# A change to a kernel

A Trainium2 kernel in raw Bass for eight cores. Each change is traced through the code before it is run; then its result is given, and at the end why.

## The inputs

From the reference program:

~~~python
kernel_name = 'mk_sandwich_d1_jaxref_1024_2e4949'
def setup_inputs(seed: int = 0):
    np.random.seed(seed)
    _w = jnp.asarray
    def _L0_attn_setup():
        import jax, jax.numpy as jnp
        import numpy as np
        HID, H, B, T = (1024, 16, 4, 2048)
        D = HID // H
        BETA_MIN, BETA_MAX, EPS = (0.8, 0.999, 1e-06)
        def _rope_cache(T, D):
            inv_freq = 1.0 / 10000.0 ** (jnp.arange(0, D, 2, dtype=jnp.float32) / D)
            t = jnp.arange(T, dtype=jnp.float32)
            freqs = t[:, None] * inv_freq[None, :]
            emb = jnp.concatenate([freqs, freqs], axis=-1)
            return (jnp.cos(emb)[None, :, None, :], jnp.sin(emb)[None, :, None, :])
        def _apply_rope(u, cos, sin):
            u1, u2 = jnp.split(u, 2, axis=-1)
            rot = jnp.concatenate([-u2, u1], axis=-1)
            return u * cos + rot * sin
        def _phi(u):
            return jax.nn.elu(u) + 1.0
        key = jax.random.key(seed)
        ks = jax.random.split(key, 8)
        s = 1.0 / np.sqrt(HID)
        x = jax.random.normal(ks[0], (B, T, HID), dtype=jnp.float32)
        Wq = jax.random.normal(ks[1], (HID, HID), dtype=jnp.float32) * s
        Wk = jax.random.normal(ks[2], (HID, HID), dtype=jnp.float32) * s
        Wv = jax.random.normal(ks[3], (HID, HID), dtype=jnp.float32) * s
        Wb = jax.random.normal(ks[4], (H, HID), dtype=jnp.float32) * s
        bb = jnp.full((H,), float(np.log(0.95 / 0.05)), dtype=jnp.float32)
        Wo = jax.random.normal(ks[5], (HID, HID), dtype=jnp.float32) * s
        bo = jnp.zeros((HID,), dtype=jnp.float32)
        scale = jnp.ones((HID,), dtype=jnp.float32)
        return {'x': x, 'Wq': Wq, 'Wk': Wk, 'Wv': Wv, 'Wb': Wb, 'bb': bb, 'Wo': Wo, 'bo': bo, 'scale': scale}
    _L0_attn_in = _L0_attn_setup()
    def _L0_ffn_setup():
        import jax, jax.numpy as jnp
        import numpy as np
        DIM = 1024
        HIDDEN = 3072
        SCALE = 1.0 / 127.0
        def _dequant(w_int, dtype):
            return w_int.astype(dtype) * jnp.asarray(SCALE, dtype)
        key = jax.random.key(seed)
        k_x, k_g, k_u, k_d = jax.random.split(key, 4)
        x = jax.random.normal(k_x, (4, 2048, DIM), dtype=jnp.float32)
        w_gate = jax.random.randint(k_g, (HIDDEN, DIM), -127, 128, dtype=jnp.int32)
        w_up = jax.random.randint(k_u, (HIDDEN, DIM), -127, 128, dtype=jnp.int32)
        w_down = jax.random.randint(k_d, (DIM, HIDDEN), -127, 128, dtype=jnp.int32)
        return {'x': x, 'w_gate': w_gate, 'w_up': w_up, 'w_down': w_down}
    _L0_ffn_in = _L0_ffn_setup()
    _d = {
        "L0_attn_x": _L0_attn_in["x"],
        "L0_attn_Wq": _L0_attn_in["Wq"],
        "L0_attn_Wk": _L0_attn_in["Wk"],
        "L0_attn_Wv": _L0_attn_in["Wv"],
        "L0_attn_Wb": _L0_attn_in["Wb"],
        "L0_attn_bb": _L0_attn_in["bb"],
        "L0_attn_Wo": _L0_attn_in["Wo"],
        "L0_attn_bo": _L0_attn_in["bo"],
        "L0_attn_scale": _L0_attn_in["scale"],
        "L0_ffn_w_gate": _L0_ffn_in["w_gate"],
        "L0_ffn_w_up": _L0_ffn_in["w_up"],
        "L0_ffn_w_down": _L0_ffn_in["w_down"],
    }
    _x0 = _d["L0_attn_x"]
    _d["L0_attn_x"] = jax.random.normal(jax.random.fold_in(jax.random.key(seed), 1), (32, 2048, 1024), dtype=_x0.dtype)
    del _x0
    return _d
~~~

## The kernel

This version passes the check below. Parts that the changes do not touch are left out, as marked.

~~~python
import math
import numpy as np
from contextlib import ExitStack
import concourse.bass as bass
import concourse.mybir as mybir
F32 = mybir.dt.float32
BF16 = mybir.dt.bfloat16
F32R = mybir.dt.float32r
I8 = mybir.dt.int8
AF = mybir.ActivationFunctionType
ALU = mybir.AluOpType
AX = mybir.AxisListType
H, D = 16, 64
# ... lines 14 to 20 left out
SPLIT = 128
FIRST, LAST = 8320, 229375
def build_core_program(n_seq=4, tiles_per_seq=4):
# ... lines 24 to 55 left out
    def sem(name):
        return ctx.enter_context(nc.semaphore(name))
    def sems(name, n):
        return [sem(f"{name}{i}") for i in range(n)]
    HM = sbt("hm", [128, 12288])
    XN1 = sbt("xn1T", [128, 2, 8, TILE], F32R)
    XN2T = sbt("xn2T", [128, 2, 8, TILE], BF16)
    QB = sbt("qb", [128, 4, HID])
    KB = sbt("kb", [128, 4, HID])
    VB = sbt("vb", [128, 4, HID])
# ... lines 66 to 79 left out
    utri_r = sbt("utri_s", [128, 128], F32R)
    iden = sbt("iden_s", [128, 128])
    wbt = sbt("wbt", [128, 8, 2, 16], F32R)
    bbt = sbt("bbt", [16, 1])
    bt_ln = sbt("bt_ln", [128, 4, 16])
    bt_P = sbt("bt_P", [128, 4, 16])
    bt_Pi = sbt("bt_Pi", [128, 4, 16])
    bt_PC = sbt("bt_PC", [128, 4, 16])
    den_s = sbt("den_s", [128, 16])
    cpool = sbt("cpool", [128, 8])
    st1 = sbt("st1", [128, 2, 3, 4])
    s1 = sbt("s1", [128, 4, 4])
    sN = sbt("sN", [128, 9, 4])
    c3s = sbt("c3s", [128, 2, 4])
    s4 = sbt("s4", [128, 6, 4])
    ps = ctx.enter_context(nc.psum_tensor("ps", [128, 8, 512], F32))
    utri = utri_r[:].bitcast(F32)
    ones = utri[:, 127:128].broadcast_to([128, 128])
    c_lneps = cpool[:, 0:1]
    c_rmseps = cpool[:, 1:2]
    c_mhalf = cpool[:, 2:3]
    c_mone = cpool[:, 3:4]
    c_invh = cpool[:, 4:5]
    c_s127 = cpool[:, 5:6]
    c_minvh = cpool[:, 6:7]
    const_ld, ln_ld, wb_ld = sem("const_ld"), sem("ln_ld"), sem("wb_ld")
    cs_ld, sc_ld = sem("cs_ld"), sem("sc_ld")
    gu_st, dn_st = sem("gu_st"), sem("dn_st")
    ring_ld = sems("ring_ld", 4)
    xn_ld, xa_ld, x1_st, x1_ld, o_st = (
        sems("xn_ld", 4), sems("xa_ld", 4), sems("x1_st", 4), sems("x1_ld", 4), sems("o_st", 4))
    z_add = sem("z_add")
    x2T_ld = sem("x2T_ld")
    p_ring, p_qkv, p_cum = sem("p_ring"), sem("p_qkv"), sem("p_cum")
    p_kT, p_dS, p_kcz, p_qT, p_sc, p_av = (
        sem("p_kT"), sem("p_dS"), sem("p_kcz"), sem("p_qT"), sem("p_sc"), sem("p_av"))
    p_x1T, p_beta, p_g, p_wo, p_f = (
# ... lines 117 to 123 stand in the diff
        sem("a_n"), sem("a_x2"), sem("a_sil"), sem("a_f"), sem("a_ln4"))
    v_set, v_wb, v_ln1, v_x1, v_beta = (
        sem("v_set"), sem("v_wb"), sem("v_ln1"), sem("v_x1"), sem("v_beta"))
    v_Pi, v_rq, v_rk, v_s0 = sem("v_Pi"), sem("v_rq"), sem("v_rk"), sem("v_s0")
    v_den, v_mask, v_av, v_st = sem("v_den"), sem("v_mask"), sem("v_av"), sem("v_st")
    v_h, v_n, v_x2, v_hm, v_f, v_ln4 = (
        sem("v_h"), sem("v_n"), sem("v_x2"), sem("v_hm"), sem("v_f"), sem("v_ln4"))
    NSET = 9
    NCONST = 3
    def four(ap):
        return ap.rearrange("p (j n) -> p j n", j=4)
    def banks2(b):
        return ps[:, b:b + 2, :].rearrange("p b n -> p (b n)")
    def heads(buf):
        return buf[:].rearrange("p c (h e) -> p c h e", e=D)
    HMb = HM[:].bitcast(BF16).rearrange("p (m u n) -> p m u n", u=2, n=TILE)
    QHL = QB[:].rearrange("p c f -> p (c f)").bitcast(BF16).rearrange(
        "p (c u f) -> p c u f", c=4, u=2)
    JUNK = HM[:, 11264:12288].bitcast(BF16).rearrange("p (i n) -> p i n", i=2)
    JUNKN = AT[:].rearrange("p h n -> p (h n)").bitcast(BF16).rearrange("p (i n) -> p i n", i=4)
    COS = HM[:, 8192:8320].rearrange("p (c e) -> p c e", c=4)
    SIN = HM[:, 8320:8448].rearrange("p (c e) -> p c e", c=4)
    scale_f = SIL[:].rearrange("p i n -> p (i n)")
    RAW = RING[:].rearrange("p s n -> p (s n)").bitcast(F32).rearrange(
        "p (s k n) -> p s k n", s=4, k=2)
    WGU = RING[:].rearrange("p s (w k n) -> p s w k n", w=2, k=8)
    WD = RING[:].rearrange("p s (r n) -> p s r n", r=2)
    qv, kv = heads(QB), heads(KB)
    xch = xd.rearrange("(t c p) f -> t c p f", c=4, p=128)
    och = outd.rearrange("(t c p) f -> t c p f", c=4, p=128)
    def g_base(t):
        return 32 + 68 * t if t >= 0 else 0
    def g_qkv(t, j, kg):
        return g_base(t) + 4 * j + kg
    def g_gu(t, m):
        return g_base(t) + (24 if t + 1 < NT else 0) + m
    def g_wo(t, half, kg):
        return g_base(t) + (48 if t >= 0 else 24) + 4 * half + kg
# ... lines 162 to 198 left out
                    load(g_dn(t, i), wdb_d[i])
    def gpsimd_program(eng):
        def load_xn(n):
            for c in range(4):
                if n >= 3:
                    eng.wait_ge(o_st[c], (n - 2) * DMA)
                elif n == 2:
                    eng.wait_ge(x1_st[c], DMA)
                    eng.wait_ge(v_n, 14 + c + 1)
                    eng.wait_ge(a_n, 12 + c + 1)
                elif n == 1:
                    eng.wait_ge(p_x1T, 2 * c + 2)
                eng.dma_start(out=XS[:, c, :], in_=xch[n, c]).then_inc(xn_ld[c], DMA)
        def store_x1(t):
            for c in range(4):
                eng.wait_ge(v_n, 18 * t + 7 + c + 1)
                eng.dma_start(out=x1_d[t % 2, c], in_=XS[:, c, :]).then_inc(x1_st[c], DMA)
        def load_x1(t, last):
            for c in range(4):
                if last:
                    eng.wait_ge(o_st[c], t * DMA)
                else:
                    eng.wait_ge(x1_st[c], (t + 2) * DMA)
                    eng.wait_ge(v_n, 18 * (t + 1) + 14 + c + 1)
                    eng.wait_ge(a_n, 18 * (t + 1) + 12 + c + 1)
                eng.dma_start(out=XS[:, c, :], in_=x1_d[t % 2, c]).then_inc(x1_ld[c], DMA)
        def store_out(t):
            for c in range(4):
                eng.wait_ge(v_ln4, 9 * t + 5 + c + 1)
                eng.dma_start(out=och[t, c], in_=XS[:, c, :]).then_inc(o_st[c], DMA)
        def add_z(a, c):
            if a % TPS == 0 and c == 0:
                return
            eng.wait_ge(v_den, 28 * a + 7 * c)
            eng.wait_ge(p_kT, 8 * a + 2 * c + 2)
            eng.wait_ge(p_dS, 8 * a + 2 * c + 2)
            eng.dma_start(out=KB[0:1, c, :], in_=RS[127:128, :], accum_op=ALU.add
# ... lines 236 to 242 stand in the diff
            eng.dma_start(out=COS, in_=cos_d[:, ti:ti + 4, :]).then_inc(cs_ld, DMA)
            eng.dma_start(out=SIN, in_=sin_d[:, ti:ti + 4, :]).then_inc(cs_ld, DMA)
        def load_scale(a):
            if a:
                eng.wait_ge(v_hm, 72 * a)
            eng.dma_start(out=scale_f, in_=sc_d[:, :]).then_inc(sc_ld, DMA)
        def load_xa(a):
            for c in range(4):
                if a + 1 < NT:
                    eng.wait_ge(p_x1T, 8 * (a + 1) + 2 * c + 2)
                else:
                    eng.wait_ge(o_st[c], (a - 1) * DMA)
                eng.dma_start(out=XS[:, c, :], in_=xch[a, c]).then_inc(xa_ld[c], DMA)
        def cast_gu(part):
            for m in range(6 * part, 6 * part + 6):
                eng.dma_start(out=wgub_d[m], in_=wgu_d[m]).then_inc(gu_st, DMA)
        def cast_dn(part):
            for i in range(3 * part, 3 * part + 3):
                eng.dma_start(out=wdb_d[i], in_=wd_d[i]).then_inc(dn_st, DMA)
        load_xn(0)
        load_cs(0)
        load_xn(1)
        eng.wait_ge(v_w, 16)
        cast_gu(0)
        for t in range(-1, NT):
            if t >= 0:
                store_x1(t)
            if t >= 1:
                load_x1(t - 1, False)
            if t >= 0 and t + 1 < NT:
                load_cs(t + 1)
            if t >= 1:
                store_out(t - 1)
            if t >= 0 and t + 2 < NT:
                load_xn(t + 2)
            if t + 1 < NT:
                for c in range(4):
# ... lines 280 to 292 left out
    def tensor_program(eng):
        def ring_wait(g):
            eng.wait_ge(ring_ld[g % 4], (g // 4 + 1) * DMA)
        def transposes(src, b0, done):
            for half in range(2):
                for j in range(4):
                    f = half * 4 + j
                    tr = eng.transpose(ps[:, b0 + half, j * 128:(j + 1) * 128],
                                       src[:, f * 128:(f + 1) * 128], iden[:])
                tr.then_inc(done, 1)
# ... lines 303 to 318 left out
        def qkv_bank_free(a, j, c):
            if j:
                prev = [a_q, a_q, a_k, a_k, a_v][j - 1]
# ... lines 322 to 334 left out
            eng.wait_ge(a_beta, 3 * a + 3)
            if a == 1:
                eng.wait_ge(v_h, 12)
            if a >= 2:
                eng.wait_ge(a_f, 4 * (a - 2) + 3)
            bl = bt_ln[:].rearrange("p c h -> p (c h)")
            eng.matmul(ps[:, 4, 0:64], utri, bl, start=True, stop=True)
            eng.matmul(ps[:, 4, 64:128], ones, bl, start=True, stop=True).then_inc(p_cum, 1)
        def gate_up(t, m):
            g, b = g_gu(t, m), 4 + 2 * (m % 2)
            ring_wait(g)
            if m == 0:
                eng.wait_ge(x2T_ld, 8 * (t + 1) * DMA)
                if t == 0:
                    eng.wait_ge(v_h, 12)
                else:
                    eng.wait_ge(a_f, 4 * t)
                    eng.wait_ge(v_f, 4 * t)
                if t + 1 < NT:
                    eng.wait_ge(a_P, 2 * (t + 1) + 2)
            if m >= 2:
                eng.wait_ge(a_sil, 24 * t + m - 1)
            for k in range(8):
                for u in range(2):
                    mm = eng.matmul(ps[:, b, :], WGU[:, g % 4, 0, k, :], XN2T[:, u, k, :],
                                    start=(k + u == 0), stop=(k == 7 and u == 1))
            mm.then_inc(p_g, 1)
            if m >= 2:
                eng.wait_ge(v_hm, 72 * t + 3 * (m - 2) + 1)
            for k in range(8):
                for u in range(2):
                    mm = eng.matmul(ps[:, b + 1, :], WGU[:, g % 4, 1, k, :], XN2T[:, u, k, :],
                                    start=(k + u == 0), stop=(k == 7 and u == 1))
            mm.then_inc(p_ring, 1)
        def kT(a, c):
            if c:
                eng.wait_ge(v_mask, 8 * a + 2 * (c - 1) + 1)
# ... lines 372 to 378 stand in the diff
            b0 = 2 if c else 0
            for h in range(16):
                rows = slice(64 * (h % 2), 64 * (h % 2) + 64)
                mm = eng.matmul(ps[rows, b0, (h // 2) * 64:(h // 2 + 1) * 64],
                                KB[:, c, h * 64:(h + 1) * 64], VB[:, c, h * 64:(h + 1) * 64],
                                start=True, stop=True, tile_position=(0, 64 * (h % 2)))
                if h >= 14:
                    mm.then_inc(p_dS, 1)
        def kcz(a, c):
            eng.wait_ge(a_kT, 8 * a + 2 * c + 2)
            eng.wait_ge(v_ks, 4 * a + c + 1)
            for hh in range(2):
                eng.matmul(ps[:, 2 + hh, :], utri_r[:], KHL32[:, 0, hh * 512:(hh + 1) * 512],
                           start=True, stop=False)
                eng.matmul(ps[:, 2 + hh, :], utri_r[:], KHL32[:, 1, hh * 512:(hh + 1) * 512],
                           start=False, stop=True).then_inc(p_kcz, 1)
        def qT(a, c):
            eng.wait_ge(v_den, 28 * a + 7 * c + 6)
            if c == 0:
                eng.wait_ge(a_dS, 8 * a + 2)
            else:
                eng.wait_ge(v_av, 8 * a + 2 * c)
                if a + 1 < NT:
                    eng.wait_ge(v_x1, 8 * (a + 1) + 2 * c)
            transposes(QB[:, c, :], 0, p_qT)
        def scores(a, c):
            eng.wait_ge(a_kT, 8 * a + 2 * c + 2)
            eng.wait_ge(a_qT, 8 * a + 2 * c + 2)
            if c < 3:
                eng.wait_ge(a_dS, 8 * a + 2 * c + 4)
            else:
                eng.wait_ge(v_den, 28 * a + 28)
            for j in range(8):
                for r in range(2):
                    rows = slice(64 * r, 64 * r + 64)
                    mm = eng.matmul(ps[:, 2 - 2 * r + j // 4, (j % 4) * 128:(j % 4 + 1) * 128],
                                    KF[rows, j, :], QF[rows, j, :], start=True, stop=True)
                    if j == 7:
                        mm.then_inc(p_sc, 1)
        def av(a, c):
# ... lines 419 to 425 left out
            for j in range(8):
                b, sl = j // 4, slice((j % 4) * 128, (j % 4 + 1) * 128)
                eng.matmul(ps[:, b, sl], S2[:, j, :], QF[:, j, :], start=(j % 4 == 0), stop=False,
                           skip_group_check=True)
            for j in range(8):
                b, sl = j // 4, slice((j % 4) * 128, (j % 4 + 1) * 128)
# ... lines 432 to 484 left out
        def wo(a):
            for half in range(2):
                for kg in range(4):
                    i = 24 + 4 * half + kg
                    eng.wait_ge(v_w, 32 * a + i + 1)
                    for c in range(4):
                        if kg == 0:
                            wo_bank_free(a, half, c)
                        for kk in range(2):
                            for u in range(2):
                                mm = eng.matmul(ps[:, 4 * half + c, :],
# ... lines 496 to 502 left out
        def wo_bank_free(a, half, c):
            t = a - 1
            if half == 0:
# ... lines 506 to 512 left out
            elif t < 0:
                if c == 0:
                    eng.wait_ge(a_P, 2 * a + 2)
# ... lines 516 to 519 left out
        def down_block(t, c, mk, g):
            for half in range(2):
                for u in range(2):
                    mm = eng.matmul(ps[:, 2 * c + half, :], HMb[:, mk, u, c * 128:(c + 1) * 128],
                                    WD[:, g % 4, mk % 2, half * 512:(half + 1) * 512],
# ... lines 525 to 581 left out
    def scalar_program(eng):
        def square(junk, src, dst):
            return eng.activation(junk, src, AF.Square, accum_out=dst)
        def weights_1(a, i):
# ... lines 586 to 593 left out
            eng.activation(w_slot(i)[:, 0], RAW[:, g % 4], AF.Identity, scale=float(SPLIT - 1)
# ... lines 595 to 605 left out
        def ln1_rstd(n):
            eng.wait_ge(v_ln1, 8 * n + 3)
            eng.activation(s1[:, 3, :], s1[:, 2, :], AF.Ln, bias=c_lneps, scale=c_minvh
                           ).then_inc(a_ln1, 1)
            eng.wait_ge(a_ln1, 10 * n + 9)
            eng.activation(st1[:, n % 2, 1, :], s1[:, 3, :], AF.Exp, scale=c_mhalf
                           ).then_inc(a_ln1, 1)
        def x1_1(n, c):
            if n >= 1 and c == 0:
                eng.wait_ge(p_ring, g_w(n - 1, 23) + 1)
            for half in range(2):
                eng.wait_ge(p_x1T, 8 * n + 2 * c + half + 1)
                eng.activation(XN1[:, 0, half * 4:half * 4 + 4, c * 128:(c + 1) * 128],
                               four(ps[:, x1_bank(n, c) + half, :]), AF.Identity,
                               scale=float(1.0 / SPLIT)).then_inc(a_x1, 1)
# ... lines 621 to 633 left out
        def beta_logits(n):
            eng.wait_ge(p_beta, 2 * n + 1)
            if n:
                eng.wait_ge(v_den, 28 * n)
            else:
                eng.wait_ge(v_wb, 2)
                eng.wait_ge(v_set, NSET)
            eng.activation(RS[0:16, 0:512], ps[0:16, 2, :], AF.Identity, bias=bbt[:, :]
                           ).then_inc(a_beta, 1)
        def beta(n):
            bl = bt_ln[:].rearrange("p c h -> p (c h)")
            eng.wait_ge(p_beta, 2 * n + 2)
            if n:
                eng.wait_ge(p_cum, n)
            eng.activation(bl, ps[:, 3, 0:64], AF.Exp, scale=c_mone).then_inc(a_beta, 1)
            eng.wait_ge(v_beta, 3 * n + 3)
            eng.activation(bl, bl, AF.Ln).then_inc(a_beta, 1)
        def evict(a, j):
            buf = [QB, KB, VB][j // 2]
            done = [a_q, a_k, a_v][j // 2]
            if j == 0 and a:
                eng.wait_ge(x2T_ld, 8 * a * DMA)
            if j == 4 and a >= 2:
                eng.wait_ge(v_ln4, 9 * (a - 1))
            for c in range(4):
                if c < 3:
                    eng.wait_ge(p_qkv, 18 * a + 3 * j + c + 1)
                else:
                    eng.wait_ge(p_ring, g_qkv(a - 1, j, 3) + 1)
                eng.activation(buf[:, c, (j % 2) * 512:(j % 2 + 1) * 512], ps[:, c, :],
                               AF.Identity).then_inc(done, 1)
        def decay(a):
            eng.wait_ge(p_cum, a + 1)
            if a:
                eng.wait_ge(v_den, 28 * a)
                eng.wait_ge(v_st, 16 * a)
            eng.activation(bt_P[:].rearrange("p c h -> p (c h)"), ps[:, 4, 0:64], AF.Exp
# ... lines 671 to 684 stand in the diff
                eng.activation(KF[:, half * 4:half * 4 + 4, :], four(ps[:, 2 + half, :]),
                               AF.Identity).then_inc(a_kT, 1)
        def keys_hi(a, c):
            if a or c:
                eng.wait_ge(z_add, z_count(a, c) * DMA)
            if c:
                eng.wait_ge(p_av, 8 * a + 2 * c)
            eng.activation(KHL32[:, 0, :], KB[:, c, :], AF.Identity).then_inc(a_ks, 1)
        def qT_evict(a, c):
            for half in range(2):
                eng.wait_ge(p_qT, 8 * a + 2 * c + half + 1)
                eng.activation(QF[:, half * 4:half * 4 + 4, :], four(ps[:, half, :]),
                               AF.Identity).then_inc(a_qT, 1)
        def dS_evict(a, c):
            b0 = 2 if c else 0
            eng.wait_ge(p_dS, 8 * a + 2 * c + 2)
            if c >= 2:
                eng.wait_ge(v_st, 16 * a + 4 * (c - 1))
            elif a:
                eng.wait_ge(v_st, 16 * a - 4 + 4 * c)
            eng.activation(DS[:, c % 2, :, :].rearrange("p j e -> p (j e)"), ps[:, b0, :],
                           AF.Identity).then_inc(a_dS, 2)
        def av_hi(a, c):
            for b in range(2):
                eng.wait_ge(p_av, 8 * a + 2 * c + b + 1)
                eng.activation(QBr[:, c, 4 * b:4 * b + 4, :], four(ps[:, b, :]), AF.Identity,
                               scale=float(1.0 / SPLIT)).then_inc(a_av, 1)
        def attention_slice(a, m):
            c = m // 5
            if m % 5 == 0 and c:
                av_hi(a, c - 1)
            if m % 5 == 0 and c < 4:
                if c == 0:
                    dS_evict(a, 0)
                kT_evict(a, c)
            if m % 5 == 1 and c < 4:
                keys_hi(a, c)
# ... lines 722 to 736 left out
        def silu(t, m):
# ... lines 738 to 741 left out
            eng.activation(SIL[:, m % 2, :], ps[:, 4 + 2 * (m % 2), :], AF.Silu, scale=c_s127
# ... lines 743 to 759 left out
        def ln4_rstd(t):
            eng.wait_ge(v_ln4, 9 * t + 3)
            eng.activation(s4[:, 4, :], s4[:, 3, :], AF.Ln, bias=c_lneps, scale=c_minvh
                           ).then_inc(a_ln4, 1)
            eng.wait_ge(a_ln4, 10 * t + 5)
            eng.activation(s4[:, 4, :], s4[:, 4, :], AF.Exp, scale=c_mhalf).then_inc(a_ln4, 1)
        def ln4_scale(t, c):
            if c == 0:
                eng.wait_ge(v_ln4, 9 * t + 5)
            eng.activation(VB[:, c, :], VB[:, c, :], AF.Identity, bias=s4[:, 5, c:c + 1],
                           scale=s4[:, 4, c:c + 1]).then_inc(a_ln4, 1)
        def norms(a):
            n, v = 18 * a, 18 * a
            for c in range(4):
                eng.wait_ge(v_h, 12 * a + 8 + c + 1)
                square(JUNKN[:, c, :], KB[:, c, :], sN[:, 0, c:c + 1]).then_inc(a_n, 1)
            eng.wait_ge(a_n, n + 4)
            eng.activation(sN[:, 1, :], sN[:, 0, :], AF.Ln, bias=c_rmseps, scale=c_invh
                           ).then_inc(a_n, 1)
            eng.wait_ge(a_n, n + 5)
            eng.activation(sN[:, 1, :], sN[:, 1, :], AF.Exp, scale=c_mhalf).then_inc(a_n, 1)
            for c in range(4):
                eng.wait_ge(v_n, v + c + 1)
                square(JUNKN[:, c, :], KB[:, c, :], sN[:, 3, c:c + 1]).then_inc(a_n, 1)
            eng.wait_ge(v_n, v + 6)
            eng.activation(sN[:, 5, :], sN[:, 4, :], AF.Ln, bias=c_lneps, scale=c_minvh
                           ).then_inc(a_n, 1)
            eng.wait_ge(a_n, n + 11)
            eng.activation(sN[:, 5, :], sN[:, 5, :], AF.Exp, scale=c_mhalf).then_inc(a_n, 1)
            for c in range(4):
                eng.wait_ge(v_n, v + 7 + c + 1)
                square(JUNKN[:, c, :], XS[:, c, :], sN[:, 3, c:c + 1]).then_inc(a_n, 1)
            eng.wait_ge(v_n, v + 14)
            eng.activation(sN[:, 8, :], sN[:, 4, :], AF.Ln, bias=c_lneps, scale=c_minvh
                           ).then_inc(a_n, 1)
            eng.wait_ge(a_n, n + 17)
            eng.activation(sN[:, 8, :], sN[:, 8, :], AF.Exp, scale=c_mhalf).then_inc(a_n, 1)
        def project(a):
            t = a - 2
            for i in range(24):
                if 1 <= i < 23:
                    weights_1(a, i + 1)
                if t >= 0:
                    if i == 0:
                        for c in range(3):
                            ln4_square(t, c)
                    if i == 1:
                        ln4_square(t, 3)
                    if i == 2:
                        ln4_rstd(t)
# ... lines 810 to 825 stand in the diff
                      ).then_inc(wb_ld, DMA)
        for dst, src in [(bbt[:, :], bb_d[:, :]), (RS[:, 128:256], u_d[:, :]),
                         (iden[:], id_d[:, :])]:
            eng.dma_start(out=dst, in_=src).then_inc(const_ld, DMA)
        eng.dma_start(out=bo_f[:], in_=bof_d[:, :]).then_inc(ln_ld, DMA)
        eng.wait_ge(v_set, NSET)
        for c in range(4):
            ln1_sums(0, c)
        ln1_rstd(0)
        for c in range(4):
            x1_1(0, c)
        beta_logits(0)
        beta(0)
        for i in range(2):
            weights_1(0, i)
        for t in range(-1, NT):
            a, n = t + 1, t + 2
            if t >= 1:
                f_evict(t - 1)
            if a < NT:
                project(a)
            elif t >= 1:
                for c in range(4):
                    ln4_square(t - 1, c)
                ln4_rstd(t - 1)
                for c in range(4):
                    ln4_scale(t - 1, c)
            for m in range(24):
                if t >= 0:
                    silu(t, m)
                if a < NT:
                    attention_slice(a, m)
                    if m in (21, 22):
                        weights_1(a, m + 3)
                if n < NT:
                    front_slice(n, m)
            if a < NT:
# ... lines 863 to 876 left out
    def vector_program(eng):
        def nvar(out, total, sq, done, n):
            eng.scalar_tensor_tensor(out, total, 1.0 / HID, total, ALU.mult, ALU.mult
                                     ).then_inc(done, 1)
            eng.wait_ge(done, n + 1)
            eng.tensor_tensor(out, out, sq, ALU.subtract).then_inc(done, 1)
        def ln1_stats(n):
            eng.wait_ge(a_ln1, 10 * n + 8)
            eng.tensor_scalar(st1[:, n % 2, 0, :], s1[:, 0, :], 1.0 / HID, None, ALU.mult
                              ).then_inc(v_ln1, 1)
            nvar(s1[:, 2, :], s1[:, 0, :], s1[:, 1, :], v_ln1, 8 * n + 1)
            eng.wait_ge(a_ln1, 10 * n + 10)
            eng.scalar_tensor_tensor(st1[:, n % 2, 2, :], st1[:, n % 2, 0, :], -1.0,
                                     st1[:, n % 2, 1, :], ALU.mult, ALU.mult).then_inc(v_ln1, 1)
        def weights_2(a, i):
            g = g_w(a, i)
            eng.wait_ge(a_w, 32 * a + i + 1)
            eng.scalar_tensor_tensor(w_slot(i)[:, 1], RAW[:, g % 4], float(SPLIT),
                                     w_slot(i)[:, 0], ALU.mult, ALU.subtract).then_inc(v_w, 1)
        def ln1_apply(n, c):
            eng.tensor_scalar(XS[:, c, :], XS[:, c, :], st1[:, n % 2, 0, c:c + 1],
                              st1[:, n % 2, 1, c:c + 1], ALU.subtract, ALU.mult
                              ).then_inc(v_ln1, 1)
        def x1_2(n, c):
            for half in range(2):
                sl = slice(half * 4, half * 4 + 4)
                eng.wait_ge(a_x1, 8 * n + 2 * c + half + 1)
                eng.scalar_tensor_tensor(XN1[:, 1, sl, c * 128:(c + 1) * 128],
                                         XN1[:, 0, sl, c * 128:(c + 1) * 128], float(1 - SPLIT),
                                         four(ps[:, x1_bank(n, c) + half, :]), ALU.mult, ALU.add
                                         ).then_inc(v_x1, 1)
        def x2_lo(a):
            for c in range(4):
                eng.wait_ge(a_x2, 4 * a + c + 1)
                eng.tensor_tensor(QHL[:, c, 1, :], KB[:, c, :], QHL[:, c, 0, :], ALU.subtract
                                  ).then_inc(v_x2, 1)
        def beta(n):
            eng.wait_ge(a_beta, 3 * n + 2)
            eng.tensor_scalar(bt_ln[:], bt_ln[:], 1.0, None, ALU.add).then_inc(v_beta, 1)
            eng.wait_ge(v_beta, 3 * n + 1)
            eng.reciprocal(bt_ln[:], bt_ln[:]).then_inc(v_beta, 1)
            eng.wait_ge(v_beta, 3 * n + 2)
            eng.tensor_scalar(bt_ln[:], bt_ln[:], 0.8, 0.999, ALU.max, ALU.min
# ... lines 920 to 932 stand in the diff
                if i < 2:
# ... lines 934 to 940 stand in the diff
                        eng.wait_ge(p_ring, g_dn(a - 2, 11) + 1)
                eng.tensor_tensor(sa, lo, cosb, ALU.mult).then_inc(done, 1)
            if step == 1:
                eng.tensor_tensor(sb, lo, sinb, ALU.mult).then_inc(done, 1)
            if step == 2:
                eng.wait_ge(done, n + 2)
                eng.tensor_tensor(lo, hi, sinb, ALU.mult).then_inc(done, 1)
            if step == 3:
                eng.wait_ge(done, n + 3)
                eng.tensor_tensor(hi, hi, cosb, ALU.mult).then_inc(done, 1)
            if step == 4:
                eng.tensor_tensor(lo, sa, lo, ALU.subtract).then_inc(done, 1)
# ... lines 953 to 961 stand in the diff
            sm = HM[:, s0 + 2048:s0 + 4096].rearrange("p (c h e) -> p c h e", c=4, e=D)
            eng.wait_ge(a_phi, 4 * a + i + 1)
            eng.scalar_tensor_tensor(buf[:, :, hs, :], buf[:, :, hs, :], 0.0, sm, ALU.max,
# ... lines 965 to 971 stand in the diff
                              ALU.mult).then_inc(v_rk, 1)
        def inverse_decay(a):
            eng.wait_ge(a_P, 2 * a + 1)
            eng.reciprocal(bt_Pi[:].rearrange("p c h -> p (c h)"),
                           bt_P[:].rearrange("p c h -> p (c h)")).then_inc(v_Pi, 1)
        def zero_state(a):
            if a % TPS == 0:
                if a:
                    eng.wait_ge(v_st, 16 * a)
                eng.memset(S2[:, :, :], 0.0).then_inc(v_s0, 1)
        def keys_lo(a, c):
            eng.wait_ge(a_ks, 4 * a + c + 1)
            eng.tensor_tensor(KHL32[:, 1, :], KB[:, c, :], KHL32[:, 0, :], ALU.subtract
                              ).then_inc(v_ks, 1)
# ... lines 986 to 992 stand in the diff
                                  QB[:, c, hh * 512:(hh + 1) * 512], ps[:, 2 + hh, :], ALU.mult
                                  ).then_inc(v_den, 1)
            eng.wait_ge(v_den, n + 2)
            eng.tensor_reduce(den_s[:, :], RS[:].rearrange("p (h e) -> p h e", e=D), AX.X, ALU.add
                              ).then_inc(v_den, 1)
            eng.wait_ge(v_den, n + 3)
            eng.scalar_tensor_tensor(den_s[:, :], bt_Pi[:, c, :], float(EPS), den_s[:, :],
                                     ALU.mult, ALU.add).then_inc(v_den, 1)
            eng.wait_ge(v_den, n + 4)
            eng.reciprocal(den_s[:, :], den_s[:, :]).then_inc(v_den, 1)
            eng.wait_ge(v_den, n + 5)
            eng.tensor_tensor(qv[:, c], qv[:, c],
                              den_s[:].unsqueeze(2).broadcast_to([128, H, D]), ALU.mult
                              ).then_inc(v_den, 1)
            eng.tensor_tensor(RS[96:128, :].rearrange("p (h e) -> p h e", e=D),
                              banks2(2)[96:128].rearrange("p (h e) -> p h e", e=D),
                              bt_P[96:128, c, :].unsqueeze(2).broadcast_to([32, H, D]), ALU.mult
                              ).then_inc(v_den, 1)
        def mask(a, c):
            for r in range(2):
                eng.wait_ge(p_sc, 8 * a + 2 * c + r + 1)
                eng.tensor_tensor(AT[:, 8 * r:8 * r + 8, :],
                                  banks2(2 - 2 * r).rearrange("p (h n) -> p h n", n=128),
                                  utri.unsqueeze(1).broadcast_to([128, 8, 128]), ALU.mult
                                  ).then_inc(v_mask, 1)
        def av_lo(a, c):
            for b in range(2):
                sl = slice(4 * b, 4 * b + 4)
                eng.wait_ge(p_av, 8 * a + 2 * c + 2)
                eng.wait_ge(a_av, 8 * a + 2 * c + b + 1)
                eng.scalar_tensor_tensor(VBr[:, c, sl, :], QBr[:, c, sl, :], float(1 - SPLIT),
                                         four(ps[:, b, :]), ALU.mult, ALU.add).then_inc(v_av, 1)
        def state(a, c):
            n = 16 * a + 4 * c
            eng.wait_ge(a_dS, 8 * a + 2 * c + 2)
            eng.wait_ge(p_av, 8 * a + 2 * c + 2)
            if c == 0:
                eng.wait_ge(v_s0, a // TPS + 1)
                eng.wait_ge(a_P, 2 * a + 2)
            pce = bt_PC[:, c, :].rearrange("p (j two) -> p j two", two=2)
            for r in range(2):
                rows, cols = slice(64 * r, 64 * r + 64), slice(64 * r, 64 * r + 64)
                eng.tensor_tensor(DS[rows, c % 2], DS[rows, c % 2], S2[rows, :, cols], ALU.add
                                  ).then_inc(v_st, 1)
            for r in range(2):
                rows, cols = slice(64 * r, 64 * r + 64), slice(64 * r, 64 * r + 64)
# ... lines 1039 to 1100 left out
        def ln4_out(t, c):
            eng.wait_ge(a_ln4, 10 * t + 6 + c + 1)
            eng.wait_ge(x1_ld[c], (t + 1) * DMA)
            eng.tensor_tensor(XS[:, c, :], VB[:, c, :], XS[:, c, :], ALU.add).then_inc(v_ln4, 1)
# ... lines 1105 to 1116 left out
        def add_output(a, half, c):
            hs = slice(half * 512, (half + 1) * 512)
            if half == 0:
                eng.wait_ge(v_h, 12 * a + c + 1)
            if c < 3:
                eng.wait_ge(p_wo, 6 * a + 3 * half + c + 1)
            else:
                eng.wait_ge(p_ring, g_w(a, 27 + 4 * half) + 1)
            eng.scalar_tensor_tensor(KB[:, c, hs], ps[:, 4 * half + c, :],
                                     st1[:, a % 2, 2, c:c + 1], KB[:, c, hs],
# ... lines 1127 to 1148 left out
            nvar(sN[:, 4, :], sN[:, 2, :], sN[:, 3, :], v_n, n + 4)
            eng.wait_ge(a_n, n + 12)
            eng.scalar_tensor_tensor(c3s[:, a % 2, :], sN[:, 2, :], 1.0 / HID, sN[:, 5, :],
                                     ALU.mult, ALU.mult).then_inc(v_n, 1)
            for c in range(4):
                eng.scalar_tensor_tensor(XS[:, c, :], KB[:, c, :], sN[:, 5, c:c + 1], XS[:, c, :],
                                         ALU.mult, ALU.add, accum_out=sN[:, 6, c:c + 1]
                                         ).then_inc(v_n, 1)
            eng.wait_ge(v_n, n + 11)
            eng.tensor_scalar(sN[:, 7, :], sN[:, 6, :], 1.0 / HID, None, ALU.mult
                              ).then_inc(v_n, 1)
            eng.wait_ge(a_n, n + 16)
            nvar(sN[:, 4, :], sN[:, 6, :], sN[:, 3, :], v_n, n + 12)
            eng.wait_ge(a_n, n + 18)
            for c in range(4):
                eng.tensor_scalar(KB[:, c, :], XS[:, c, :], sN[:, 7, c:c + 1], sN[:, 8, c:c + 1],
                                  ALU.subtract, ALU.mult).then_inc(v_n, 1)
        for i, val in enumerate([LNEPS, EPS, -0.5, -1.0, 1.0 / HID, SCALE127, -1.0 / HID]):
            eng.memset(cpool[:, i:i + 1], float(val)).then_inc(v_set, 1)
        eng.memset(cpool[:, 7:8], 0.0).then_inc(v_set, 1)
        eng.wait_ge(const_ld, NCONST * DMA)
        eng.tensor_copy(utri_r[:], RS[:, 128:256]).then_inc(v_set, 1)
        eng.wait_ge(wb_ld, DMA)
        wb32 = RS[:, 0:128].rearrange("p (k h) -> p k h", h=16)
        eng.tensor_scalar(wbt[:, :, 0, :], wb32, float(SPLIT - 1), None, ALU.mult
                          ).then_inc(v_wb, 1)
        eng.wait_ge(v_wb, 1)
        eng.scalar_tensor_tensor(wbt[:, :, 1, :], wb32, float(SPLIT), wbt[:, :, 0, :], ALU.mult,
                                 ALU.subtract).then_inc(v_wb, 1)
        eng.wait_ge(const_ld, NCONST * DMA)
        eng.tensor_copy(utri_r[:], RS[:, 128:256]).then_inc(v_set, 1)
        def project(a):
            t = a - 2
            for i in range(24):
                if 1 <= i < 23:
                    weights_2(a, i + 1)
                if t >= 0 and i == 1:
# ... lines 1186 to 1214 stand in the diff
            ln1_apply(0, c)
        for c in range(4):
            x1_2(0, c)
        beta(0)
        for i in range(2):
            weights_2(0, i)
        for t in range(-1, NT):
            a, n = t + 1, t + 2
            if t >= 1:
                f_evict(t - 1)
            if a < NT:
                project(a)
            elif t >= 1:
                ln4_var(t - 1)
                ln4_shift(t - 1)
                for c in range(4):
                    ln4_out(t - 1, c)
            for m in range(24):
                if t >= 0:
                    hm(t, m)
                if a < NT:
                    attention_slice(a, m)
                    if m in (21, 22):
                        weights_2(a, m + 3)
                if n < NT:
                    front_slice(n, m)
            if a < NT:
                residual(a)
                outputs(a)
                norms(a)
                x2_lo(a)
            if n < NT:
                for i in range(2):
                    weights_2(n, i)
        f_evict(NT - 1)
        ln4_var(NT - 1)
        ln4_shift(NT - 1)
        for c in range(4):
            ln4_out(NT - 1, c)
# ... lines 1254 to 1261 left out
def prep_weights(Wq, Wk, Wv, Wb, bb, Wo, bo, scale, w_gate, w_up, w_down):
# ... lines 1263 to 1266 left out
    out = {
# ... lines 1268 to 1273 left out
        "lnscale": np.ascontiguousarray(
            np.broadcast_to(scale.reshape(1, HID), (128, HID))),
# ... lines 1276 to 1288 left out
    inv = 1.0 / 10000.0 ** (np.arange(0, D, 2, dtype=np.float64) / D)
# ... lines 1290 to 1324 left out
~~~

## The check

Each version is built for the chip and then run in the instruction-level simulator with its race detector on. The run must end, and the outputs must be finite and agree with the reference within bounds. A version can fail by a data race, a semaphore race, a deadlock, NaN or inf, wrong values, a read of memory that it has not written, or a refusal by the build. The simulator fills memory that was never written with NaN and refuses most reads of bytes that still belong to an earlier tile.

## Change 1, to the kernel above

~~~diff
--- before.py
+++ after.py
@@ -117,7 +117,8 @@
         sem("p_x1T"), sem("p_beta"), sem("p_g"), sem("p_wo"), sem("p_f"))
     a_w, v_w = sem("a_w"), sem("v_w")
     a_ln1, a_x1, a_beta = sem("a_ln1"), sem("a_x1"), sem("a_beta")
-    a_q, a_k, a_v, a_P, a_phi = sem("a_q"), sem("a_k"), sem("a_v"), sem("a_P"), sem("a_phi")
+    a_q, a_k, a_v, a_P = sem("a_q"), sem("a_k"), sem("a_v"), sem("a_P")
+    a_neg, a_phi = sem("a_neg"), sem("a_phi")
     a_kT, a_dS, a_qT, a_av = sem("a_kT"), sem("a_dS"), sem("a_qT"), sem("a_av")
     a_ks, v_ks = sem("a_ks"), sem("v_ks")
     a_n, a_x2, a_sil, a_f, a_ln4 = (
@@ -236,7 +237,7 @@
                           ).then_inc(z_add, DMA)
         def load_cs(a):
             if a == 1:
-                eng.wait_ge(v_rk, 18)
+                eng.wait_ge(v_rk, 16)
             if a >= 2:
                 eng.wait_ge(p_ring, g_dn(a - 2, 11) + 1)
             ti = (a % TPS) * 4
@@ -372,7 +373,7 @@
             transposes(KB[:, c, :], 2, p_kT)
         def dS(a, c):
             if c == 0:
-                eng.wait_ge(v_rk, 18 * a + 18)
+                eng.wait_ge(v_rk, 16 * a + 16)
                 eng.wait_ge(a_v, 8 * a + 8)
             else:
                 eng.wait_ge(v_den, 28 * a + 7 * (c - 1) + 7)
@@ -671,14 +672,21 @@
                            ).then_inc(a_P, 1)
             eng.activation(bt_PC[:].rearrange("p c h -> p (c h)"), ps[:, 4, 64:128], AF.Exp
                            ).then_inc(a_P, 1)
-        def phi_exp(a, i):
+        def phi_neg(a, i):
             half = i % 2
             if i < 2:
-                eng.wait_ge(v_rq, 16 * a + 8 * half + 7)
+                eng.wait_ge(v_rq, 14 * a + 7 * half + 6)
             else:
-                eng.wait_ge(v_rk, 18 * a + 7 * half + 7)
+                eng.wait_ge(v_rk, 16 * a + 6 * half + 6)
+            hs = slice(8 * half, 8 * half + 8)
+            sm = HM[:, half * 4096 + 2048:half * 4096 + 4096].rearrange(
+                "p (c h e) -> p c h e", c=4, e=D)
+            eng.activation(sm, (qv if i < 2 else kv)[:, :, hs, :], AF.Relu, scale=c_mone
+                           ).then_inc(a_neg, 1)
+        def phi_exp(a, i):
+            eng.wait_ge(a_neg, 4 * a + i + 1)
             sm = HM[:, (i % 2) * 4096 + 2048:(i % 2) * 4096 + 4096]
-            eng.activation(sm, sm, AF.Exp).then_inc(a_phi, 1)
+            eng.activation(sm, sm, AF.Exp, scale=c_mone).then_inc(a_phi, 1)
         def kT_evict(a, c):
             for half in range(2):
                 eng.wait_ge(p_kT, 8 * a + 2 * c + half + 1)
@@ -810,16 +818,13 @@
                     if i in (4, 5):
                         ln4_scale(t, 2 * i - 8)
                         ln4_scale(t, 2 * i - 7)
-                if i == 8:
-                    phi_exp(a, 0)
                 if i == 12:
                     decay(a)
-                if i == 14:
-                    phi_exp(a, 1)
-                if i == 18:
-                    phi_exp(a, 2)
-                if i == 22:
-                    phi_exp(a, 3)
+                for half, first in [(0, 8), (1, 13), (2, 16), (3, 20)]:
+                    if i == first:
+                        phi_neg(a, half)
+                    if i == first + 1:
+                        phi_exp(a, half)
                 if i % 4 == 3:
                     evict(a, i // 4)
         eng.dma_start(out=RS[:, 0:128], in_=wb_d[:, :, :].rearrange("p k h -> p (k h)")
@@ -920,13 +925,12 @@
                               ).then_inc(v_beta, 1)
         def rope(a, i, step):
             buf, done = (qv, v_rq) if i < 2 else (kv, v_rk)
-            n = 16 * a + 8 * i if i < 2 else 18 * a + 7 * (i - 2)
+            n = 14 * a + 7 * i if i < 2 else 16 * a + 6 * (i - 2)
             hs = slice(8 * (i % 2), 8 * (i % 2) + 8)
             lo, hi = buf[:, :, hs, 0:32], buf[:, :, hs, 32:64]
             s0 = (i % 2) * 4096
             sa = HM[:, s0:s0 + 1024].rearrange("p (c h e) -> p c h e", c=4, e=32)
             sb = HM[:, s0 + 1024:s0 + 2048].rearrange("p (c h e) -> p c h e", c=4, e=32)
-            sm = HM[:, s0 + 2048:s0 + 4096].rearrange("p (c h e) -> p c h e", c=4, e=D)
             cosb = COS.unsqueeze(2).broadcast_to([128, 4, 8, 32])
             sinb = SIN.unsqueeze(2).broadcast_to([128, 4, 8, 32])
             if step == 0:
@@ -934,7 +938,7 @@
                     eng.wait_ge(a_q, 8 * a + 4 * i + 4)
                 else:
                     eng.wait_ge(a_k, 8 * a + 4 * (i - 2) + 4)
-                    eng.wait_ge(v_rq, 16 * a + 8 * (i - 2) + 8)
+                    eng.wait_ge(v_rq, 14 * a + 7 * (i - 2) + 7)
                 if i == 0:
                     eng.wait_ge(cs_ld, 2 * (a + 1) * DMA)
                     if a >= 2:
@@ -953,9 +957,6 @@
             if step == 5:
                 eng.wait_ge(done, n + 4)
                 eng.tensor_tensor(hi, hi, sb, ALU.add).then_inc(done, 1)
-            if step == 6:
-                eng.wait_ge(done, n + 6)
-                eng.tensor_scalar(sm, buf[:, :, hs, :], 0.0, None, ALU.min).then_inc(done, 1)
         def phi_sum(a, i, buf, done):
             hs = slice(8 * (i % 2), 8 * (i % 2) + 8)
             s0 = (i % 2) * 4096
@@ -965,7 +966,7 @@
                                      ALU.add).then_inc(done, 1)
         def k_scale(a, i):
             hs = slice(8 * (i % 2), 8 * (i % 2) + 8)
-            eng.wait_ge(v_rk, 18 * a + 2 * i + 11)
+            eng.wait_ge(v_rk, 16 * a + 2 * i + 9)
             eng.wait_ge(v_Pi, a + 1)
             eng.tensor_tensor(kv[:, :, hs, :], kv[:, :, hs, :],
                               bt_Pi[:, :, hs].unsqueeze(3).broadcast_to([128, 4, 8, D]),
@@ -986,7 +987,7 @@
         def den(a, c):
             n = 28 * a + 7 * c
             if c == 0:
-                eng.wait_ge(v_rq, 16 * a + 16)
+                eng.wait_ge(v_rq, 14 * a + 14)
             for hh in range(2):
                 eng.wait_ge(p_kcz, 8 * a + 2 * c + hh + 1)
                 eng.tensor_tensor(RS[:, hh * 512:(hh + 1) * 512],
@@ -1186,29 +1187,26 @@
                     ln4_var(t)
                 if t >= 0 and i == 3:
                     ln4_shift(t)
-                for half, first in [(0, 4), (1, 10), (2, 14), (3, 18)]:
-                    for step in range(7):
+                for half, first in [(0, 4), (1, 9), (2, 13), (3, 17)]:
+                    for step in range(6):
                         if i == first + step // 2:
                             rope(a, half, step)
-                if t >= 0 and i == 7:
-                    ln4_out(t, 0)
-                if t >= 0 and i == 8:
-                    ln4_out(t, 1)
-                    ln4_out(t, 2)
-                if i == 9:
+                if t >= 0 and i in (7, 8):
+                    ln4_out(t, 2 * i - 14)
+                    ln4_out(t, 2 * i - 13)
+                if i == 12:
                     phi_sum(a, 0, qv, v_rq)
-                    if t >= 0:
-                        ln4_out(t, 3)
-                if i == 13:
+                if i == 16:
                     inverse_decay(a)
-                if i == 17:
                     phi_sum(a, 1, qv, v_rq)
+                if i == 20:
+                    phi_sum(a, 2, kv, v_rk)
                 if i == 21:
-                    phi_sum(a, 2, kv, v_rk)
+                    k_scale(a, 2)
                 if i == 22:
-                    k_scale(a, 2)
-            phi_sum(a, 3, kv, v_rk)
-            k_scale(a, 3)
+                    phi_sum(a, 3, kv, v_rk)
+                if i == 23:
+                    k_scale(a, 3)
             zero_state(a)
         ln1_stats(0)
         for c in range(4):
~~~

### Trace

1. Hunks in order.
 - The semaphore `a_neg` is added.
 - `load_cs(1)` waits `v_rk` 16 instead of 18.
 - `dS(a, 0)` waits `v_rk` 16a+16.
 - Scalar gains `phi_neg`, which reads QB or KB and writes HM columns `half*4096+2048` to `half*4096+4095` by Relu with scale `c_mone`. `phi_exp` now waits `a_neg` and uses scale `c_mone`.
 - The scalar schedule puts phi_neg/phi_exp at i = 8/9, 13/14, 16/17 and 20/21.
 - `rope` loses step 6. Its base `n` becomes 14a+7i for q and 16a+6(i-2) for k.
 - k's step 0 waits `v_rq` 14a+7(i-2)+7.
 - `k_scale` waits `v_rk` 16a+2i+9.
 - `den` waits `v_rq` 14a+14.
 - The vector schedule puts ropes at first = 4, 9, 13, 17, phi_sums at 12, 16, 20, 22, k_scales at 21 and 23, and `inverse_decay` at 16. The `ln4_out` calls are regrouped.

2. `a_neg`: one increment per `phi_neg`, four per a, in the order 0, 1, 2, 3. `phi_exp(a, i)` waits 4a+i+1. At a=0 these are 1, 2, 3, 4, and each follows its own phi_neg on the same queue. The wait also orders the read of `sm` after its write on that engine. The new name is defined beside `a_phi`. This count agrees.

3. Values: the old code took min(u, 0), then exp. The new one takes Relu(-u) = max(-u, 0), then exp of its negation, which is exp(min(u, 0)). `c_mone` holds -1.0 from the cpool memsets, and scalar starts with `eng.wait_ge(v_set, NSET)`. The Trainium skill's ScalarE page allows a per-partition pointer as scale. Both operands are in SBUF, with shape 128 x 4 x 8 x 64 (8*64 = 512 elements per c). The values are the same.

4. `v_rk` counts. Is the k numbering right for the new order? Rope 2 runs at i = 13 to 15 and adds 6 (1 to 6). Rope 3 runs at i = 17 to 19 with n = 16a+6 and takes the count to 12. `phi_sum(a, 2)` at 20 gives 13. `k_scale(a, 2)` at 21 waits 2*2+9 = 13 and gives 14. `phi_sum(a, 3)` at 22 gives 15. `k_scale(a, 3)` at 23 waits 15 and gives 16. `dS` and `load_cs(1)` wait for 16 and `phi_neg` for 6 and 12. Here the base of 6 for rope 3 fits, because phi_sum 2 comes after rope 3. The k side is consistent.

5. `v_rq` counts. Does the q numbering fit its order in the same way? The base is `n = 14 * a + 7 * i if i < 2`, so rope 1 has n = 7 at a=0. That presumes seven increments before rope 1: six rope steps and one phi_sum. The schedule is `[(0, 4), (1, 9), (2, 13), (3, 17)]` with `i == first + step // 2`:
 - i=4: rope 0 steps 0, 1; v_rq reaches 2.
 - i=5: steps 2, 3. Step 2 waits 2 and step 3 waits 3; the count reaches 4.
 - i=6: steps 4, 5. Step 5 waits 4; the count reaches 6.
 - i=9: rope 1 steps 0, 1. Step 0 waits `a_q` 8; the count reaches 8.
 - i=10: rope 1 step 2 does `eng.wait_ge(done, n + 2)`, which is 9. The count is 8.

6. Can another increment supply the ninth? `phi_sum(a, 0, qv, v_rq)` stands at `if i == 12:` on the same vector stream, two trips after the wait. `phi_sum(a, 1, qv, v_rq)` is at i=16. Part of the vector program is left out, so an unseen increment needs ruling out. The earlier code had base 16a+8i, with seven rope steps and one phi_sum before rope 1, exactly 8 increments. Its own step-6 wait of n+6 and the closing total of 16 leave no room for a further increment, and the new total of 14 = 12+2 matches `den`. No other printed line increments `v_rq`. The wait for 9 is therefore never met.

7. Does the vector queue reach i=10? Rope 0 needs `a_q` 4, from scalar's evict j=0 at i=3. Rope 1 needs `a_q` 8, from evict j=1 at i=7. Neither evict lies behind a new wait, since scalar's first new block is at i=8. `phi_neg(0, 0)` waits `v_rq` 6, which is met after i=6. `weights_2` needs `a_w`, which scalar issues ahead: through i=9 scalar only needs `v_rq` 6 and `a_neg` 1. So vector gets to i=10 and stops there on its own later instruction.

8. Consequence elsewhere: scalar at i=13 waits 14a+7+6 = 13 in `phi_neg(a, 1)`, beyond the 8 reached, so it stops too. Vector gives no further `v_w`, so the weight projections on the tensor queue starve as well. Nothing breaks the block.

9. Removed waits: step 6 waited n+6 on vector, and its reader role passes to `phi_neg`, which waits for 6 of rope 0 (both step 4 and step 5 done). For `sm` at HM 2048 to 4095 in a=0, no printed line has used these bytes earlier. The rope 0 temporaries occupy HM 0 to 2047, disjoint from `sm`. Rope 1 uses 4096 to 6143. No overlap arises before the stall.

10. `ln4_out`: at i=7 the calls are c = 0, 1 and at i=8 c = 2, 3, only for t >= 0. Order 0 to 3 is kept, so `v_ln4` numbering is unchanged. These trips come at a >= 2, after the stall.

11. Weighing: the scalar rewrite and the k numbering hold. The q numbering still counts phi_sum 0 before rope 1, while the schedule moved it to i=12 behind rope 1. On every schedule the vector queue waits at a=0, i=10 for `v_rq` 9 with only 8 increments ahead of it. No race or bad value is seen to come earlier. The forecast is a hang.

Verdict before the run: it deadlocks (chance of passing: 2 in 100).

### Result

The version deadlocked.

~~~text
DeadlockException: Deadlock detected!
simulate(): machine quiescent with 5 timeline(s) still parked — deadlock:
  Core 0: DVE waits for an instruction of its own.
  Core 0: DVE is stuck at I-38503 (EventSemaphore, just before kernel.py:951): v_rq (Sem175) is 8 and must be >= 9. DVE I-38504 (TensorTensor, kernel.py:951) would add 1, but comes 1 instruction after this wait, on the same engine; 215 more instructions would add to it.
  Core 0: PE is stuck at I-2537 (EventSemaphore, just before kernel.py:313): v_w (Sem148) is 12 and must be >= 13. DVE I-38508 (TensorScalarPtr, kernel.py:899) would add 1, but comes 5 instructions after I-38503, where DVE is stuck; 499 more instructions would add to it.
  Core 0: PL is stuck at I-54621 (EventSemaphore, just before kernel.py:259): v_w (Sem148) is 12 and must be >= 16. DVE I-38508 (TensorScalarPtr, kernel.py:899) would add 1, but comes 5 instructions after I-38503, where DVE is stuck; 499 more instructions would add to it.
  Core 0: SP is stuck at I-109 (EventSemaphore, just before kernel.py:181): v_w (Sem148) is 12 and must be >= 13. DVE I-38508 (TensorScalarPtr, kernel.py:899) would add 1, but comes 5 instructions after I-38503, where DVE is stuck; 499 more instructions would add to it.
  Core 0: ACT is stuck at I-47568 (EventSemaphore, just before kernel.py:595): p_ring (Sem133) is 12 and must be >= 13. PE I-2557 (Matmult, kernel.py:313) would add 1, but comes 20 instructions after I-2537, where PE is stuck; 1075 more instructions would add to it.
~~~

## Trying a fix

Step 5 found this fault: DVE's rope 1 step 2 waits for `v_rq` 9 at 8, because the base `14 * a + 7 * i` still counts phi_sum 0. A repair can use base 6i, `phi_neg` waits of 6 and 12, and first waits of 13 and 14 for the k ropes, keeping the new schedule.

~~~diff
--- before.py
+++ after.py
@@ -676,5 +676,5 @@
             half = i % 2
             if i < 2:
-                eng.wait_ge(v_rq, 14 * a + 7 * half + 6)
+                eng.wait_ge(v_rq, 14 * a + 6 * half + 6)
             else:
                 eng.wait_ge(v_rk, 16 * a + 6 * half + 6)
@@ -926,5 +926,5 @@
         def rope(a, i, step):
             buf, done = (qv, v_rq) if i < 2 else (kv, v_rk)
-            n = 14 * a + 7 * i if i < 2 else 16 * a + 6 * (i - 2)
+            n = 14 * a + 6 * i if i < 2 else 16 * a + 6 * (i - 2)
             hs = slice(8 * (i % 2), 8 * (i % 2) + 8)
             lo, hi = buf[:, :, hs, 0:32], buf[:, :, hs, 32:64]
@@ -939,5 +939,5 @@
                 else:
                     eng.wait_ge(a_k, 8 * a + 4 * (i - 2) + 4)
-                    eng.wait_ge(v_rq, 14 * a + 7 * (i - 2) + 7)
+                    eng.wait_ge(v_rq, 14 * a + i + 11)
                 if i == 0:
                     eng.wait_ge(cs_ld, 2 * (a + 1) * DMA)
~~~

Rope 1 step 2 now waits for 8, which steps 0 and 1 supply. Phi_sum 0 and 1 then give 13 and 14, ahead of ropes 2 and 3, so `phi_neg` 2 and 3 overwrite `sm` only after its old readers. Each scalar wait needs an earlier vector trip, and each phi_sum an earlier scalar trip. The total of 14 matches `den`. The remaining risk is a left-out consumer or a fault in later blocks that the hang hid; both look small. Chance of passing: 89 in 100.

The patched version passed the check.

The run confirms that counts 8, 12, 13 and 14 let the program end with right values and no race reported; the patched version was not run on a chip. The patch cures the fault and keeps the new schedule and the Relu rewrite. The three lines ran together, so none is proven alone. The raised first wait of rope 2 names an increment already ahead of it on DVE, so no overlap is given up.

## Why change 1 failed

A base count inside one instruction stream has to equal the increments issued ahead of it. Before the change, `phi_sum(a, 0, qv, v_rq)` at i=9 stood ahead of rope 1 at i=10, and the base included it.

A chip would hang too. By the code, the wait needs an increment placed after it in the same instruction stream, and the Trainium skill's page on debugging hangs lists an unsatisfiable semaphore wait as a cause.

The trace in hindsight. The forecast was right, with the true cause. Step 5 decided it, and step 6 closed the alternative supplier; its inference over left-out vector lines is borne out by the message, which puts the next increment behind the wait.

Step 8 is false in part: "scalar at i=13 waits 14a+7+6 = 13 in `phi_neg(a, 1)`, beyond the 8 reached, so it stops too." The wait value is right, but the message has ACT parked earlier in its queue, before the activation in `weights_1`, on `p_ring` 13 with 12 reached. Step 8's starved projections agree with PE's wait for `v_w` 13 at 12. Step 7's "through i=9 scalar only needs `v_rq` 6 and `a_neg` 1" holds for the new waits alone: `evict` at i=3 and i=7 also waits for `p_qkv` and `p_ring`. DVE did reach i=10 all the same.

Steps 3 and 9 and the `v_rk` counts of step 4 fit the patched version, which leaves the Relu rewrite and those counts alone. Step 4's "The k side is consistent." goes too far: at a=0 the keys' step 0 wait for `v_rq` 7 (i=2) would be met by rope 1's first step, before phi_sum 0, and the patched version raises it to 13.

To carry over. When a schedule edit moves an increment past other increments of the same semaphore, recount the base of every wait on that semaphore in the new issue order, since matching end totals (here 14) do not show that the intermediate values fit.
